# A change to a kernel

A Trainium2 kernel in raw Bass. Each change is traced through the code before it is run; then its result is given, and at the end why.

## The inputs

The reference program's inputs, by name, type and shape:

~~~text
x: float32 [64, 64, 512]
itok_B_0_6: int32 [64]
L0_cond_W: float32 [512, 512]
L0_cond_A: float32 [8, 16, 512]
L0_cond_Bm: float32 [8, 512, 16]
L0_cond_scalings: float32 [8]
L0_ffn_Wsh_up: float32 [2, 512, 256]
L0_ffn_Wsh_down: float32 [2, 256, 512]
L0_ffn_Wrt_up: float32 [16, 512, 256]
L0_ffn_Wrt_down: float32 [16, 256, 512]
L0_ffn_W_router: float32 [512, 16]
~~~

## The kernel

This version passes the check below. Parts that the changes do not touch are left out, as marked.

~~~python
from contextlib import ExitStack
import concourse.bass as bass
# ... lines 3 to 13 stand in the diff
HK = H // P
D = 256
DM = D // P
E_SH, E_RT = 2, 16
K_TOP = 2
# ... lines 19 to 21 left out
CHUNK = 256
NT = CHUNK // P
NB = CHUNK // S
NC = TOK // CHUNK
TT = TOK // P
EM = E_SH * DM
EARLY = 4
LATE = NC - EARLY
NJ = (TOK * K_TOP + E_RT * (P - 1)) // P
# ... lines 31 to 38 stand in the diff
            return ctx.enter_context(nc.sbuf_tensor(name, shape, dt))
        def sem(name):
            return ctx.enter_context(nc.semaphore(name))
        def sems(name, n=2):
            return [sem(f"{name}{s}") for s in range(n)]
        xc_dram = nc.dram_tensor("xc_dram", [TOK, H], F32, kind="Internal").ap()
# ... lines 45 to 61 stand in the diff
            for shape, dt in sizes:
# ... lines 63 to 76 stand in the diff
            return views
        wt, at_, bmt, wr = carve([((HK, H), F32), ((HK, AR), F32), ((H,), F32), ((HK, E_RT), F32)])
        ex, acc0, acc1, pref, past = carve([((TT, E_RT + 1), F32), ((TT, E_RT), F32), ((TT, E_RT), F32),
# ... lines 80 to 88 stand in the diff
        iota_p = sb("iota_p", [P, P], BF16)
        iota_j = sb("iota_j", [P, NJ])
        iota_e = sb("iota_e", [P, E_RT])
# ... lines 92 to 118 left out
        hi_f = sb("hi_f", [P, K_TOP, TT])
        lo_f = sb("lo_f", [P, K_TOP, TT])
        tile_e_f = sb("tile_e_f", [P, NJ])
# ... lines 122 to 127 stand in the diff
        XA, COND, XPOSE, LOGIT = bank[0], bank[1:3], bank[3:5], bank[5]
# ... lines 129 to 135 stand in the diff
        xa_ready, xam_ready = sem("xa_ready"), sem("xam_ready")
        cond_ready, rows_ready = sem("cond_ready"), sem("rows_ready")
        xpose_ready, condT_ready = sem("xpose_ready"), sem("condT_ready")
        rows_stored, condT_stored = sems("rows_stored"), sems("condT_stored")
        logit_ready, logit_copied, best_ready = sem("logit_ready"), sem("logit_copied"), sem("best_ready")
        place_found, top_ready = sem("place_found"), sem("top_ready")
        onehot_ready, prefix_ready = sem("onehot_ready"), sem("prefix_ready")
        shifted_ready, exp_ready = sem("shifted_ready"), sem("exp_ready")
# ... lines 144 to 150 stand in the diff
        r_up_ready, r_gelu_ready = sem("r_up_ready"), sem("r_gelu_ready")
        midT_psum, midT_ready = sem("midT_psum"), sem("midT_ready")
        r_dn_ready, rrow_ready = sem("r_dn_ready"), sem("rrow_ready")
        rrow_stored = sems("rrow_stored")
        c_idx_first, c_idx_ready = sem("c_idx_first"), sem("c_idx_ready")
        c_s_loaded, c_r_loaded = sems("c_s_loaded"), sems("c_r_loaded")
        c_half, c_ready, c_stored = sem("c_half"), sem("c_ready"), sems("c_stored")
        block = ctx.enter_context(nc.Block())
        def flat(ap):
            return ap.rearrange("p k t -> p (k t)")
        def chunk_rows(dram, c):
            return dram[bass.ds(c * CHUNK, CHUNK), :].rearrange("(t p) h -> p t h", p=P)
        def chunk_T(dram, c):
# ... lines 164 to 170 stand in the diff
                sp.dma_start(dst, src).then_inc(w_cond, 16)
            sp.dma_start(sc_col[:], scal).then_inc(w_cond, 16)
# ... lines 173 to 184 stand in the diff
                sp.wait_ge(rows_ready, NT * c + NT)
# ... lines 186 to 217 stand in the diff
                    sp.wait_ge(rrow_ready, j + 1)
                    sp.dma_start(tile_rows(r_dram, j), rrow[s]).then_inc(rrow_stored[s], 16)
            def sum_loads(k, first=False):
                for s in range(2):
                    n = 2 * k + s
                    if not first:
                        sp.wait_ge(c_stored[s], 16 * k)
                    sp.dma_start(c_s[s], tile_rows(s_dram, n)).then_inc(c_s_loaded[s], 16)
            def sum_stores(k):
                for s in range(2):
                    n = 2 * k + s
                    sp.wait_ge(c_ready, n + 1)
                    sp.dma_start(tile_rows(out, n), c_s[s]).then_inc(c_stored[s], 16)
            def late_chunk(i, s, more, first=False):
                k = 2 * i + s - EARLY
                sp.wait_ge(rows_stored[s], 16 * (A_HALF + i - EARLY // 2 + 1))
                sum_loads(k, first)
                shared_chunk(i, s, more)
                sum_stores(k)
            sp.wait_ge(xgT_psum, NJ)
            for s in range(2):
                late_chunk(EARLY // 2, s, True, first=(s == 0))
            with sp.Fori(EARLY // 2 + 1, A_HALF - 1) as i:
# ... lines 241 to 247 stand in the diff
                sum_stores(k)
            for s in range(2):
                sp.wait_ge(c_stored[s], 16 * NC)
        @block.gpsimd
        def _(pool):
# ... lines 253 to 263 left out
            pool.wait_ge(masks, 3)
            nc.gpsimd.affine_select(out=ident[:], in_=ident[:], compare_op=ALU.not_equal, fill=1.0, base=0,
# ... lines 266 to 279 stand in the diff
            def gather(i, s, first):
                j = 2 * i + s
                copied = idx_first if first else idx_ready
                if not first:
                    pool.wait_ge(xgT_psum, j - 1)
                nc.gpsimd.tensor_copy(slot_idx[s][:], tok[:, bass.ds(j, 1)]).then_inc(copied, 1)
# ... lines 286 to 316 left out
            with pool.Fori(EARLY // 2 + 1, A_HALF) as i:
                for s in range(2):
                    gather_back(2 * i + s - EARLY, False)
                    add_x(i, s)
            for k in range(LATE, NC):
# ... lines 322 to 387 stand in the diff
            def link(ins):
                steps[0] += 1
                ins.then_inc(v_step, 1)
                dve.wait_ge(v_step, steps[0])
            dve.wait_ge(w_cond, 6 * 16)
# ... lines 393 to 397 left out
            def mask_xa(c, s):
                dve.wait_ge(xa_ready, c + 1)
                nc.vector.tensor_tensor(
                    xam[s][:].rearrange("p (b t) -> p b t", b=NB), XA[:, 0:CHUNK].rearrange("p (b t) -> p b t", b=NB),
                    mask[:, bass.ds(c * NB, NB)].unsqueeze(2).to_broadcast([P, NB, S]), ALU.mult,
                ).then_inc(xam_ready, 1)
            def cond_T(c, i, s, first=False):
                if not first:
                    dve.wait_ge(condT_stored[s], 16 * i)
                for t in range(NT):
                    dve.wait_ge(xpose_ready, NT * c + t + 1)
                    nc.vector.tensor_copy(hid[s][:, :, t * P:(t + 1) * P],
                                          XPOSE[t][:].rearrange("p (k t) -> p k t", k=HK)).then_inc(condT_ready, 1)
            def top(c, s):
                dve.wait_ge(logit_ready, c + 1)
                nc.vector.tensor_copy(lg_c[s][:], LOGIT[:, 0:NT * E_RT].rearrange("p (t e) -> p t e", t=NT)).then_inc(logit_copied, 1)
                dve.wait_ge(logit_copied, c + 1)
                nc.vector.tensor_copy(lg[:, bass.ds(c * NT, NT), :], lg_c[s][:])
                for t in range(NT):
                    nc.vector.max(best_c[s][:, t, :], lg_c[s][:, t, :]).then_inc(best_ready, 1)
                dve.wait_ge(best_ready, c * NT + NT)
                nc.vector.tensor_copy(best[:, bass.ds(c * NT, NT), :], best_c[s][:, :, 0:K_TOP])
                for t in range(NT):
                    nc.vector.max_index(best_i_c[s][:, t, :], best_c[s][:, t, :], lg_c[s][:, t, :]).then_inc(place_found, 1)
# ... lines 422 to 446 stand in the diff
                                    ALU.subtract).then_inc(shifted_ready, 1)
            for r in range(K_TOP):
# ... lines 449 to 454 stand in the diff
            link(nc.vector.tensor_tensor(gate[:, 1, :], gate[:, 0, :], ex[:, :, E_RT], ALU.mult))
            dve.wait_ge(prefix_ready, 1)
            link(nc.vector.tensor_copy(acc0, TOT[:].rearrange("p (t e) -> p t e", t=TT)))
            src, dst, d = acc0, acc1, 1
            while d < TT:
                nc.vector.tensor_copy(dst[:, 0:d, :], src[:, 0:d, :])
                link(nc.vector.tensor_tensor(dst[:, d:, :], src[:, d:, :], src[:, :TT - d, :], ALU.add))
                src, dst, d = dst, src, 2 * d
# ... lines 463 to 488 left out
            for g in range(NG):
# ... lines 490 to 498 left out
                nc.vector.tensor_scalar(in_val[s][:, :, 1, :], in_tile[s], part_f[:], None,
                                        ALU.mult).then_inc(place_ready, 1)
# ... lines 501 to 531 stand in the diff
            def cond_products(c, i, s, first=False):
                pe.wait_ge(act_loaded[s], 16 * (i + 1))
                if not first:
                    pe.wait_ge(xam_ready, c)
                for k in range(HK):
                    last = mm(XA[:, 0:CHUNK], at_[:, k, :], act_in[s][:, k, :], start=(k == 0), stop=(k == HK - 1))
                last.then_inc(xa_ready, 1)
                for t in range(NT):
                    if not first:
                        pe.wait_ge(rows_ready, NT * c - NT + t + 1)
                    for k in range(HK):
                        last = mm(COND[t][:], act_in[s][:, k, t * P:(t + 1) * P], wt[:, k, :], start=(k == 0), stop=False)
# ... lines 544 to 556 left out
            def router_products(c, s, first=False):
# ... lines 558 to 560 left out
                for t in range(NT):
                    for k in range(HK):
                        last = mm(LOGIT[:, t * E_RT:(t + 1) * E_RT], hid[s][:, k, t * P:(t + 1) * P], wr[:, k, :],
# ... lines 564 to 575 left out
            with pe.Fori(1, A_HALF) as i:
                cond_step(2 * i, i, 0)
# ... lines 578 to 583 stand in the diff
                mm(TOT[:], ones[:], oh_sum[:].rearrange("p t e -> p (t e)"), start=True, stop=True).then_inc(prefix_ready, 1)
            def inversion_products(g):
                pe.wait_ge(place_ready, g + 1)
                for n in range(GRP):
                    last = mm(INV[:, 0:2 * NJ], in_part[g % 2][:, n, :], in_val[g % 2][:, n, :, :].rearrange("p a j -> p (a j)"),
                              start=(g == 0 and n == 0), stop=(g == NG - 1 and n == GRP - 1))
# ... lines 590 to 615 stand in the diff
            shared_up(0, 1)
            shared_down(0, 0, first=True)
# ... lines 618 to 630 left out
            def r_transpose_x(j, i, s, first=False):
# ... lines 632 to 634 left out
                for k in range(HK):
                    last = nc.tensor.transpose(R_XT[s][:, k * P:(k + 1) * P], xg[s][:, k * P:(k + 1) * P], ident[:])
                last.then_inc(xgT_psum, 1)
            def r_up(j, s, first=False):
                e = pe.value_load(tile_e[0:1, bass.ds(j, 1)], min_val=0, max_val=E_RT - 1)
                pe.wait_ge(xgT_ready, j + 1)
# ... lines 641 to 648 stand in the diff
                if not first:
                    pe.wait_ge(midT_ready, j - 1)
                for m in range(DM):
                    last = nc.tensor.transpose(R_MT[s][:, m * P:(m + 1) * P], mid[s][:, m * P:(m + 1) * P], ident[:])
                last.then_inc(midT_psum, 1)
            def r_down(j, s, first=False):
                e = pe.value_load(tile_e[0:1, bass.ds(j, 1)], min_val=0, max_val=E_RT - 1)
                pe.wait_ge(midT_ready, j + 1)
# ... lines 657 to 666 stand in the diff
            r_up(0, 0, first=True)
            r_transpose_x(1, 0, 1, first=True)
# ... lines 669 to 701 left out
def kernel(x, itok_B_0_6, L0_cond_W, L0_cond_A, L0_cond_Bm, L0_cond_scalings, L0_ffn_Wsh_up, L0_ffn_Wsh_down,
# ... lines 703 to 706 left out
    def blocks(w, e, k, n):
        return np.ascontiguousarray(np.asarray(w).reshape(e, k, P, n).transpose(2, 0, 1, 3))
    x = np.asarray(x)
    a = np.asarray(L0_cond_A).reshape(AR, H)
    arrays = {
        "xT": np.ascontiguousarray(x.reshape(NC, CHUNK, HK, P).transpose(0, 3, 2, 1)).reshape(NC, P, HK * CHUNK),
        "x_rows": np.ascontiguousarray(x.reshape(TOK, H)),
        "idx": np.asarray(itok_B_0_6),
        "WT": blocks(np.asarray(L0_cond_W).T, 1, HK, H)[:, 0],
# ... lines 716 to 725 stand in the diff
    nc = bacc.Bacc("TRN2", target_bir_lowering=False, num_devices=1)
    args = [nc.dram_tensor(name, v.shape, mybir.dt.from_np(v.dtype), kind="ExternalInput").ap()
# ... lines 728 to 732 left out
~~~

## The check

Each version is built for the chip and then run in the instruction-level simulator with its race detector on. The run must end, and the outputs must be finite and agree with the reference within bounds. A version can fail by a data race, a semaphore race, a deadlock, NaN or inf, wrong values, a read of memory that it has not written, or a refusal by the build. The simulator fills memory that was never written with NaN and refuses most reads of bytes that still belong to an earlier tile.

## Change 1, to the kernel above

~~~diff
--- before.py
+++ after.py
@@ -3,11 +3,13 @@
 from concourse import mybir
 F32 = mybir.dt.float32
 BF16 = mybir.dt.bfloat16
+F16 = mybir.dt.float16
 I32 = mybir.dt.int32
 U32 = mybir.dt.uint32
 ALU = mybir.AluOpType
 ACT = mybir.ActivationFunctionType
 AX_X = mybir.AxisListType.X
+RMAX = bass.bass_isa.ReduceOp.max
 P = 128
 B, S, H = 64, 64, 512
 TOK = B * S
@@ -31,8 +33,19 @@
 NJ += NJ % 2
 GRP = 8
 NG = TT // GRP * K_TOP
-assert EARLY == 4 and NC % 2 == 0 and NC == E_RT and EM == HK and NG == 2 * EARLY
-def adaln_moe_kernel(nc, xT, x_rows, idx, WT, AT, BmT, scal, sh_up, sh_dn, rt_up, rt_dn, w_r, out):
+WU, WD = HK * D, DM * H
+UP_HI, UP_LO, DN_HI, DN_LO = 0, WU, 2 * WU, 2 * WU + WD
+WE = 2 * (WU + WD)
+SPLITS = 2 * (E_RT + 1)
+A_HALF = NC // 2
+SCALED = SH_UP, SH_DN, RT_UP, RT_DN, C_EARLY, C_ALL = range(6)
+SH_FIRST, SH_REST, ROUTED = range(3)
+EXP_ONE = 1 << 23
+TOP = 14
+BIAS = 127
+HEAD = 2 * (TOP + 1) + H.bit_length() - 1 - (TOP + 1)
+assert EARLY == 4 and EARLY <= A_HALF and NC % 4 == 0 and NC == E_RT and EM == HK and NG == 2 * EARLY
+def adaln_moe_kernel(nc, xT, x_rows, idx, WT, AT, BmT, scal, sh_up, sh_dn, rt_w, w_r, out):
     ctx = ExitStack()
     with ctx:
         def sb(name, shape, dt=F32):
@@ -45,17 +58,22 @@
         xcT_dram = nc.dram_tensor("xcT_dram", [NC, P, HK * CHUNK], F32, kind="Internal").ap()
         s_dram = nc.dram_tensor("s_dram", [TOK, H], F32, kind="Internal").ap()
         r_dram = nc.dram_tensor("r_dram", [NJ * P, H], F32, kind="Internal").ap()
-        shu = sb("shu", [P, E_SH, HK, D])
-        shd = sb("shd", [P, E_SH, DM, H])
-        rtu = sb("rtu", [P, E_RT, HK, D])
-        rtd = sb("rtd", [P, E_RT, DM, H])
+        shw = sb("shw", [P, E_SH, WE], F16)
+        rtw = sb("rtw", [P, E_RT + 1, WE], F16)
+        def arrived(e):
+            return rtw[:, bass.ds(e, 1), :].rearrange("p a n -> p (a n)").bitcast(F32)
+        spare = rtw[:, E_RT, :].bitcast(F32)
+        condT_in = spare[:, 0:HK * CHUNK]
+        xres = spare[:, HK * CHUNK:].rearrange("p (t h) -> p t h", t=NT)
         act_in = [sb(f"act_in{s}", [P, HK, CHUNK]) for s in range(2)]
         rows = [sb(f"rows{s}", [P, NT, H]) for s in range(2)]
         hid = [sb(f"hid{s}", [P, HK, CHUNK]) for s in range(2)]
         xam = [sb(f"xam{s}", [P, CHUNK]) for s in range(2)]
-        xres = [sb(f"xres{s}", [P, NT, H]) for s in range(2)]
-        mid = [sb(f"mid{s}", [P, D]) for s in range(2)]
-        midT = [sb(f"midT{s}", [P, DM, P]) for s in range(2)]
+        actT = [v[:].rearrange("p k t -> p (k t)").bitcast(F16).rearrange("p (a k t) -> p a k t", a=2, k=HK) for v in act_in]
+        hidT = [v[:].rearrange("p k t -> p (k t)").bitcast(F16).rearrange("p (a k t) -> p a k t", a=2, k=EM) for v in hid]
+        tmp = sb("tmp", [P, EM * CHUNK])
+        mid = [tmp[:, s * D:(s + 1) * D] for s in range(2)]
+        midT = [tmp[:, (2 + s) * D:(3 + s) * D].bitcast(F16).rearrange("p (a m t) -> p a m t", a=2, m=DM) for s in range(2)]
         region = sb("region", [P, HK * H + HK * AR + H + HK * E_RT])
         def carve(sizes):
             at, views = 0, []
@@ -63,14 +81,14 @@
                 n = 1
                 for d in shape:
                     n *= d
-                words = n * (2 if dt is BF16 else 4) // 4
+                words = n * (4 if dt is F32 else 2) // 4
                 v = region[:, at:at + words]
                 at += words
                 if dt is not F32:
                     v = v.bitcast(dt)
                 if len(shape) == 2:
                     v = v.rearrange("p (a b) -> p a b", a=shape[0])
-                elif len(shape) == 3:
+                if len(shape) == 3:
                     v = v.rearrange("p (a b c) -> p a b c", a=shape[0], b=shape[1])
                 views.append(v)
             assert at <= HK * H + HK * AR + H + HK * E_RT
@@ -80,9 +98,9 @@
                                             ((TT, E_RT), F32), ((NJ, E_RT), BF16)])
         inv_bufs = carve([((GRP, P), BF16), ((GRP, NJ), BF16), ((GRP, 2, NJ), BF16)] * 2)
         in_part, in_tile, in_val = inv_bufs[0::3], inv_bufs[1::3], inv_bufs[2::3]
-        routed_bufs = carve([((H,), F32), ((HK, P), F32), ((H,), F32)] * 2)
+        routed_bufs = carve([((H,), F32), ((2, HK, P), F16), ((H,), F32)] * 2)
         xg, xgT, rrow = routed_bufs[0::3], routed_bufs[1::3], routed_bufs[2::3]
-        c_s, c_r0, c_r1 = xg, [v.rearrange("p a b -> p (a b)") for v in xgT], rrow
+        c_s, c_r0, c_r1 = carve([((H,), F32)] * 6)[0::3], carve([((H,), F32)] * 6)[1::3], carve([((H,), F32)] * 6)[2::3]
         ident = sb("ident", [P, P])
         lower = sb("lower", [P, P], BF16)
         ones = sb("ones", [P, P], BF16)
@@ -122,6 +140,17 @@
         tile_e = sb("tile_e", [P, NJ], I32)
         tok_f = sb("tok_f", [P, NJ])
         tok = sb("tok", [P, NJ], I32)
+        lot_max = sb("lot_max", [P, 2, E_RT])
+        c_chunk = sb("c_chunk", [P, NC])
+        largest = sb("largest", [P, len(SCALED)])
+        largest_all = sb("largest_all", [P, len(SCALED)])
+        expo = sb("expo", [P, len(SCALED)], I32)
+        neg_expo = sb("neg_expo", [P, len(SCALED)], I32)
+        scale = sb("scale", [P, len(SCALED)], I32)
+        unscale = sb("unscale", [P, len(SCALED)], I32)
+        un_up, to_mid, un_dn = sb("un_up", [P, 3]), sb("to_mid", [P, 3]), sb("un_dn", [P, 3])
+        def col(v, n):
+            return v[:, n:n + 1]
         slot_idx = [sb(f"slot_idx{s}", [P, 1], I32) for s in range(2)]
         row_idx = [sb(f"row_idx{s}", [P, K_TOP], I32) for s in range(2)]
         bank = [ctx.enter_context(nc.psum_tensor(f"bank{i}", [P, 512], F32)) for i in range(8)]
@@ -129,7 +158,15 @@
         PRE, TOT, INV = bank[6], bank[7], bank[0]
         UP, DOWN = bank[1:3], bank[3:5]
         R_XT, R_UP, R_MT, R_DN = [bank[0], bank[5]], bank[6:8], bank[1:3], bank[3:5]
-        w_cond, w_shared, w_routed = sem("w_cond"), sem("w_shared"), sem("w_routed")
+        w_cond, w_shared = sem("w_cond"), sem("w_shared")
+        w_loaded = sems("w_loaded", 4)
+        lot_max_ready, largest_ready, reduced, scale_ready, un_ready = (
+            sem("lot_max_ready"), sem("largest_ready"), sem("reduced"), sem("scale_ready"), sem("un_ready"))
+        w_half, w_split, c_chunk_ready = sem("w_half"), sem("w_split"), sem("c_chunk_ready")
+        condT_loaded, condT_scaled, condT_half, actT_ready = (
+            sem("condT_loaded"), sem("condT_scaled"), sem("condT_half"), sem("actT_ready"))
+        gelu_scaled, hid_half, hid_ready = sem("gelu_scaled"), sem("hid_half"), sem("hid_ready")
+        xgT_half, midT_half = sem("xgT_half"), sem("midT_half")
         iotas, masks, consts = sem("iotas"), sem("masks"), sem("consts")
         v_step = sem("v_step")
         act_loaded, act_used = sems("act_loaded"), sem("act_used")
@@ -144,7 +181,7 @@
         place_ready, place_used, sorted_ready = sem("place_ready"), sem("place_used"), sem("sorted_ready")
         up_ready, gelu_ready = sem("up_ready"), sem("gelu_ready")
         down_ready, shared_ready = sem("down_ready"), sem("shared_ready")
-        x_loaded, sum_ready = sems("x_loaded"), sem("sum_ready")
+        x_loaded, sum_ready = sem("x_loaded"), sem("sum_ready")
         idx_first, idx_ready = sem("idx_first"), sem("idx_ready")
         xg_loaded = sems("xg_loaded")
         xgT_psum, xgT_ready = sem("xgT_psum"), sem("xgT_ready")
@@ -164,7 +201,24 @@
             return dram[bass.ds(c, 1)].rearrange("a p n -> p (a n)")
         def tile_rows(dram, n):
             return dram[bass.ds(n * P, P), :]
-        A_HALF = NC // 2
+        def parts(eng, prog, hi, lo, src, half, n, done):
+            eng.tensor_copy(hi, src).then_inc(half, 1)
+            prog.wait_ge(half, n)
+            eng.tensor_tensor(lo, src, hi, ALU.subtract).then_inc(done, 1)
+        def condT_of(first):
+            return tmp[:] if first else condT_in
+        def split_condT(eng, prog, c, s, first=False):
+            prog.wait_ge(condT_scaled, c + 1)
+            if not first:
+                prog.wait_ge(up_ready, EM * c - EM)
+            parts(eng, prog, actT[s][:, 0], actT[s][:, 1], condT_of(isinstance(c, int) and c == 0).rearrange("p (k t) -> p k t", k=HK),
+                  condT_half, c + 1, actT_ready)
+        def split_hid(eng, prog, c, s, first=False):
+            prog.wait_ge(gelu_scaled, c + 1)
+            if not first:
+                prog.wait_ge(down_ready, NT * c - NT)
+            parts(eng, prog, hidT[s][:, 0], hidT[s][:, 1], tmp[:].rearrange("p (k t) -> p k t", k=EM),
+                  hid_half, c + 1, hid_ready)
         @block.sync
         def _(sp):
             for dst, src in ((at_, AT), (wt, WT), (bmt, BmT), (wr, w_r)):
@@ -173,12 +227,12 @@
             sp.dma_start(idx_b[:], idx.partition_broadcast(P)).then_inc(w_cond, 16)
             for c in range(2):
                 sp.dma_start(flat(act_in[c][:]), chunk_T(xT, c)).then_inc(act_loaded[c], 16)
-            sp.dma_start(shu[:], sh_up).then_inc(w_shared, 16)
-            sp.dma_start(shd[:], sh_dn).then_inc(w_shared, 16)
+            sp.dma_start(arrived(0), sh_up).then_inc(w_shared, 16)
+            sp.dma_start(spare, sh_dn).then_inc(w_shared, 16)
+            for r in range(4):
+                sp.dma_start(arrived(r + 1), rt_w[:, r, :]).then_inc(w_loaded[r], 16)
             def cond_chunk(i, s, more):
                 c = 2 * i + s
-                sp.dma_start(rtu[:, bass.ds(c, 1)], rt_up[:, bass.ds(c, 1)]).then_inc(w_routed, 16)
-                sp.dma_start(rtd[:, bass.ds(c, 1)], rt_dn[:, bass.ds(c, 1)]).then_inc(w_routed, 16)
                 if more:
                     sp.wait_ge(act_used, c + 1)
                     sp.dma_start(flat(act_in[s][:]), chunk_T(xT, c + 2)).then_inc(act_loaded[s], 16)
@@ -186,32 +240,42 @@
                 sp.dma_start(chunk_rows(xc_dram, c), rows[s][:]).then_inc(rows_stored[s], 16)
                 sp.wait_ge(condT_ready, NT * c + NT)
                 sp.dma_start(chunk_T(xcT_dram, c), flat(hid[s][:])).then_inc(condT_stored[s], 16)
-            with sp.Fori(0, A_HALF - 1) as i:
+            with sp.Fori(0, E_RT // 4 - 1) as i:
                 for s in range(2):
                     cond_chunk(i, s, True)
+                    sp.wait_ge(w_split, 2)
+                    for r in (2 * s, 2 * s + 1):
+                        n = 4 * i + r
+                        sp.wait_ge(lot_max_ready, n + 1)
+                        sp.dma_start(arrived(n + 5), rt_w[:, bass.ds(n + 4, 1), :].rearrange("p a n -> p (a n)")).then_inc(w_loaded[r], 16)
+            with sp.Fori(E_RT // 4 - 1, A_HALF - 1) as i:
+                for s in range(2):
+                    cond_chunk(i, s, True)
+            sp.wait_ge(condT_stored[0], 16)
+            sp.dma_start(condT_of(True), chunk_T(xcT_dram, 0)).then_inc(condT_loaded, 16)
             for s in range(2):
                 cond_chunk(A_HALF - 1, s, False)
-            def load_condT(c, s):
-                sp.dma_start(flat(act_in[s][:]), chunk_T(xcT_dram, c)).then_inc(act_loaded[s], 16)
-            def load_x(c, s):
-                sp.dma_start(xres[s][:], chunk_rows(x_rows, c)).then_inc(x_loaded[s], 16)
+            def load_condT(c):
+                sp.dma_start(condT_in, chunk_T(xcT_dram, c)).then_inc(condT_loaded, 16)
+            def load_x(c):
+                sp.dma_start(xres, chunk_rows(x_rows, c)).then_inc(x_loaded, 16)
+            sp.wait_ge(w_split, SPLITS)
             for s in range(2):
-                load_x(s, s)
-                sp.wait_ge(act_used, NC)
                 sp.wait_ge(condT_stored[s], 16 * A_HALF)
-                load_condT(s, s)
-            def shared_chunk(i, s, more):
+            sp.wait_ge(condT_scaled, 1)
+            load_condT(1)
+            load_x(0)
+            def shared_chunk(i, s, more, first=False):
                 c = 2 * i + s
-                if more:
-                    sp.wait_ge(up_ready, EM * c + EM)
-                    load_condT(c + 2, s)
+                if more and not first:
+                    sp.wait_ge(actT_ready, c + 1)
+                    load_condT(c + 1)
                 sp.wait_ge(sum_ready, c + 1)
                 sp.dma_start(chunk_rows(s_dram, c), rows[s][:]).then_inc(rows_stored[s], 16)
                 if more:
-                    load_x(c + 2, s)
-            with sp.Fori(0, EARLY // 2) as i:
-                for s in range(2):
-                    shared_chunk(i, s, True)
+                    load_x(c + 1)
+            for c in range(EARLY):
+                shared_chunk(c // 2, c % 2, True, first=(c == 0))
             with sp.Fori(0, NJ // 2) as i:
                 for s in range(2):
                     j = 2 * i + s
@@ -241,7 +305,7 @@
                 for s in range(2):
                     late_chunk(i, s, True)
             for s in range(2):
-                late_chunk(A_HALF - 1, s, False)
+                late_chunk(A_HALF - 1, s, s == 0)
             for k in range(LATE, NC):
                 sp.wait_ge(rows_stored[k % 2], 16 * (A_HALF + k // 2 + 1))
                 sum_loads(k)
@@ -266,14 +330,27 @@
                                     pattern=[[-1, P]], channel_multiplier=1).then_inc(consts, 1)
             nc.gpsimd.affine_select(out=lower[:], in_=lower[:], compare_op=ALU.is_gt, fill=0.0, base=0,
                                     pattern=[[1, P]], channel_multiplier=-1).then_inc(consts, 1)
+            def reduce_max(n, a, b):
+                pool.wait_ge(largest_ready, n)
+                nc.gpsimd.partition_all_reduce(largest_all[:, a:b], largest[:, a:b], P, RMAX).then_inc(reduced, 1)
+            reduce_max(1, SH_UP, RT_UP)
+            reduce_max(2, RT_UP, C_ALL)
             def add_x(i, s):
                 c = 2 * i + s
                 pool.wait_ge(shared_ready, NT * c + NT)
-                pool.wait_ge(x_loaded[s], 16 * (i + 1))
-                nc.gpsimd.tensor_tensor(rows[s][:], rows[s][:], xres[s][:], ALU.add).then_inc(sum_ready, 1)
-            with pool.Fori(0, EARLY // 2) as i:
-                for s in range(2):
-                    add_x(i, s)
+                pool.wait_ge(x_loaded, 16 * (c + 1))
+                nc.gpsimd.tensor_tensor(rows[s][:], rows[s][:], xres, ALU.add).then_inc(sum_ready, 1)
+            for c in range(EARLY + 2):
+                if c < 2:
+                    pool.wait_ge(act_used, NC - 1 + c)
+                if c <= EARLY:
+                    split_condT(nc.gpsimd, pool, c, c % 2, first=c < 2)
+                if c == 1:
+                    reduce_max(3, C_ALL, C_ALL + 1)
+                if 1 <= c <= EARLY:
+                    split_hid(nc.gpsimd, pool, c - 1, (c - 1) % 2, first=c < 3)
+                if c >= 2:
+                    add_x((c - 2) // 2, c % 2)
             pool.wait_ge(sorted_ready, 1)
             for s in range(2):
                 pool.wait_ge(rows_stored[s], 16 * A_HALF)
@@ -322,66 +399,117 @@
                 gather_back(k, False)
         @block.scalar
         def _(act):
+            def high(dst, src, n):
+                nc.scalar.activation(dst, src, ACT.Copy, scale=col(scale, n).bitcast(F32)).then_inc(w_half, 1)
+            def high_routed(e):
+                act.wait_ge(w_split, 2 * e + 1)
+                high(rtw[:, bass.ds(e, 1), UP_HI:UP_HI + WU].rearrange("p a n -> p (a n)"), arrived(e + 1)[:, 0:WU], RT_UP)
+                act.wait_ge(w_split, 2 * e + 2)
+                high(rtw[:, bass.ds(e, 1), DN_HI:DN_HI + WD].rearrange("p a n -> p (a n)"), arrived(e + 1)[:, WU:], RT_DN)
+            def scale_condT(c, n=C_ALL):
+                act.wait_ge(condT_loaded, 16 * (c + 1))
+                v = condT_of(isinstance(c, int) and c == 0)
+                nc.scalar.activation(v, v, ACT.Copy, scale=col(scale, n).bitcast(F32)).then_inc(condT_scaled, 1)
             def cond_rows(i, s, first=False):
                 c = 2 * i + s
                 if not first:
                     act.wait_ge(rows_stored[s], 16 * i)
+                    act.wait_ge(c_chunk_ready, c - 1)
                 for t in range(NT):
                     act.wait_ge(cond_ready, NT * c + t + 1)
                     nc.scalar.copy(rows[s][:, t, :], COND[t][:]).then_inc(rows_ready, 1)
-            for s in range(2):
-                cond_rows(0, s, first=True)
-            with act.Fori(1, A_HALF) as i:
-                for s in range(2):
-                    cond_rows(i, s)
+            cond_rows(0, 0, first=True)
+            cond_rows(0, 1, first=True)
+            act.wait_ge(scale_ready, 1)
+            high(shw[:, :, UP_HI:UP_HI + WU], arrived(0).rearrange("p (e n) -> p e n", e=E_SH), SH_UP)
+            high(shw[:, :, DN_HI:DN_HI + WD], spare.rearrange("p (e n) -> p e n", e=E_SH), SH_DN)
+            cond_rows(1, 0)
+            with act.Fori(1, A_HALF // 2) as i:
+                cond_rows(i, 1)
+                cond_rows(i + 1, 0)
+            act.wait_ge(scale_ready, 2)
+            with act.Fori(A_HALF // 2, A_HALF - 1) as i:
+                cond_rows(i, 1)
+                for n in range(2):
+                    high_routed(4 * i - NC + n)
+                cond_rows(i + 1, 0)
+                for n in range(2):
+                    high_routed(4 * i - NC + 2 + n)
+            scale_condT(0, C_EARLY)
+            cond_rows(A_HALF - 1, 1)
+            for n in range(4):
+                high_routed(E_RT - 4 + n)
             act.wait_ge(shifted_ready, 1)
             nc.scalar.activation(ex, ex, ACT.Exp).then_inc(exp_ready, 1)
-            def gelus(i, s):
-                c = 2 * i + s
+            def gelus(c, n=SH_REST, first=False):
+                if not first:
+                    act.wait_ge(hid_ready, c)
                 for em in range(EM):
                     act.wait_ge(up_ready, EM * c + em + 1)
-                    nc.scalar.activation(hid[s][:, em, :], UP[em % 2][:, 0:CHUNK], ACT.Gelu).then_inc(gelu_ready, 1)
-            def shared_rows(i, s):
+                    nc.scalar.activation(tmp[:, em * CHUNK:(em + 1) * CHUNK], UP[em % 2][:, 0:CHUNK], ACT.Gelu,
+                                         scale=col(un_up, n)).then_inc(gelu_ready, 1)
+                act.wait_ge(gelu_ready, EM * c + EM)
+                nc.scalar.activation(tmp[:], tmp[:], ACT.Copy, scale=col(to_mid, n)).then_inc(gelu_scaled, 1)
+            def shared_rows(i, s, n=SH_REST):
                 c = 2 * i + s
                 act.wait_ge(rows_stored[s], 16 * (A_HALF + i))
                 for t in range(NT):
                     act.wait_ge(down_ready, NT * c + t + 1)
-                    nc.scalar.copy(rows[s][:, t, :], DOWN[t][:]).then_inc(shared_ready, 1)
-            def shared_phase(i0, i1):
-                gelus(i0, 0)
-                with act.Fori(i0, i1 - 1) as i:
-                    gelus(i, 1)
-                    shared_rows(i, 0)
-                    gelus(i + 1, 0)
-                    shared_rows(i, 1)
-                gelus(i1 - 1, 1)
-                shared_rows(i1 - 1, 0)
-                shared_rows(i1 - 1, 1)
-            for s in range(2):
-                act.wait_ge(condT_stored[s], 16 * A_HALF)
-            shared_phase(0, EARLY // 2)
+                    nc.scalar.activation(rows[s][:, t, :], DOWN[t][:], ACT.Copy, scale=col(un_dn, n)).then_inc(shared_ready, 1)
+            act.wait_ge(un_ready, 1)
+            scale_condT(1, C_EARLY)
+            act.wait_ge(actT_ready, 1)
+            gelus(0, SH_FIRST, first=True)
+            for c in range(1, EARLY):
+                if c + 1 == EARLY:
+                    act.wait_ge(un_ready, 3)
+                scale_condT(c + 1, C_EARLY if c + 1 < EARLY else C_ALL)
+                gelus(c, SH_FIRST)
+                shared_rows((c - 1) // 2, (c - 1) % 2, SH_FIRST)
+            shared_rows((EARLY - 1) // 2, (EARLY - 1) % 2, SH_FIRST)
             def r_gelu(j, s):
                 act.wait_ge(r_up_ready, j + 1)
-                nc.scalar.activation(mid[s][:], R_UP[s][:, 0:D], ACT.Gelu).then_inc(r_gelu_ready, 1)
+                nc.scalar.activation(mid[s], R_UP[s][:, 0:D], ACT.Gelu, scale=col(un_up, ROUTED)).then_inc(r_gelu_ready, 1)
+            def r_high(j, s):
+                act.wait_ge(xgT_psum, j + 1)
+                nc.scalar.activation(xgT[s][:, 0], R_XT[s][:].rearrange("p (k t) -> p k t", k=HK), ACT.Copy,
+                                     scale=col(scale, C_ALL).bitcast(F32)).then_inc(xgT_half, 1)
             def r_rows(j, i, s, first=False):
                 if not first:
                     act.wait_ge(rrow_stored[s], 16 * i)
                 act.wait_ge(r_dn_ready, j + 1)
-                nc.scalar.copy(rrow[s], R_DN[s][:]).then_inc(rrow_ready, 1)
+                nc.scalar.activation(rrow[s], R_DN[s][:], ACT.Copy, scale=col(un_dn, ROUTED)).then_inc(rrow_ready, 1)
+            r_high(0, 0)
             r_gelu(0, 0)
+            r_high(1, 1)
             r_gelu(1, 1)
+            r_high(2, 0)
             r_rows(0, 0, 0, first=True)
             r_gelu(2, 0)
+            r_high(3, 1)
             r_rows(1, 0, 1, first=True)
             with act.Fori(1, NJ // 2 - 1) as i:
                 r_gelu(2 * i + 1, 1)
+                r_high(2 * i + 2, 0)
                 r_rows(2 * i, i, 0)
                 r_gelu(2 * i + 2, 0)
+                r_high(2 * i + 3, 1)
                 r_rows(2 * i + 1, i, 1)
             r_gelu(NJ - 1, 1)
             r_rows(NJ - 2, NJ // 2 - 1, 0)
             r_rows(NJ - 1, NJ // 2 - 1, 1)
-            shared_phase(EARLY // 2, A_HALF)
+            scale_condT(EARLY + 1)
+            gelus(EARLY)
+            with act.Fori(EARLY // 2, A_HALF - 1) as i:
+                scale_condT(2 * i + 2)
+                gelus(2 * i + 1)
+                shared_rows(i, 0)
+                scale_condT(2 * i + 3)
+                gelus(2 * i + 2)
+                shared_rows(i, 1)
+            gelus(NC - 1)
+            shared_rows(A_HALF - 1, 0)
+            shared_rows(A_HALF - 1, 1)
         @block.vector
         def _(dve):
             steps = [0]
@@ -422,25 +550,90 @@
                 dve.wait_ge(place_found, c * NT + NT)
                 nc.vector.tensor_copy(chosen[:, :, bass.ds(c * NT, NT)],
                                       best_i_c[s][:, :, 0:K_TOP].rearrange("p t r -> p r t")).then_inc(top_ready, 1)
+            def row_max(c, s):
+                dve.wait_ge(rows_ready, NT * c + NT)
+                nc.vector.tensor_reduce(c_chunk[:, bass.ds(c, 1)], rows[s][:].rearrange("p t h -> p (t h)"), AX_X, ALU.max,
+                                        apply_absolute_value=True).then_inc(c_chunk_ready, 1)
+            def lot_maxima(c, i, s):
+                for r in (2 * s, 2 * s + 1):
+                    e = 4 * i + r
+                    dve.wait_ge(w_loaded[r], 16 * (i + 1))
+                    nc.vector.tensor_reduce(lot_max[:, :, bass.ds(e, 1)].rearrange("p u a -> p (u a)"),
+                                            arrived(e + 1).rearrange("p (u n) -> p u n", u=2), AX_X, ALU.max,
+                                            apply_absolute_value=True).then_inc(lot_max_ready, 1)
+            def scales(n, a, b):
+                dve.wait_ge(reduced, n)
+                link(nc.vector.tensor_scalar(expo[:, a:b], largest_all[:, a:b].bitcast(I32), 255 * EXP_ONE, None, ALU.bitwise_and))
+                link(nc.vector.tensor_scalar(neg_expo[:, a:b], expo[:, a:b], float(30 * EXP_ONE), -1.0, ALU.max, ALU.mult))
+                link(nc.vector.tensor_scalar(unscale[:, a:b], neg_expo[:, a:b], -1.0, float(-TOP * EXP_ONE), ALU.mult, ALU.add))
+                nc.vector.tensor_scalar(scale[:, a:b], neg_expo[:, a:b], float((TOP + 2 * BIAS) * EXP_ONE), None,
+                                        ALU.add).then_inc(scale_ready, 1)
+            def result_scales(n, c, up, dn):
+                link(nc.vector.tensor_tensor(col(un_up, n), col(unscale, c).bitcast(F32), col(unscale, up).bitcast(F32), ALU.mult))
+                nc.vector.tensor_scalar(col(to_mid, n).bitcast(I32), col(un_up, n).bitcast(I32), -1.0,
+                                        float((2 * BIAS - HEAD) * EXP_ONE), ALU.mult, ALU.add)
+                nc.vector.scalar_tensor_tensor(col(un_dn, n), col(un_up, n), float(1 << HEAD), col(unscale, dn).bitcast(F32),
+                                               ALU.mult, ALU.mult).then_inc(un_ready, 1)
+            def low(dst, src, n, hi, half):
+                dve.wait_ge(w_half, half)
+                nc.vector.scalar_tensor_tensor(dst, src, col(scale, n).bitcast(F32), hi, ALU.mult, ALU.subtract).then_inc(w_split, 1)
+            def low_routed(e):
+                def part(at):
+                    return rtw[:, bass.ds(e, 1), at:at + WU].rearrange("p a n -> p (a n)")
+                low(part(UP_LO), arrived(e + 1)[:, 0:WU], RT_UP, part(UP_HI), 2 * e + 3)
+                low(part(DN_LO), arrived(e + 1)[:, WU:], RT_DN, part(DN_HI), 2 * e + 4)
             mask_xa(0, 0)
+            dve.wait_ge(w_shared, 2 * 16)
+            nc.vector.tensor_reduce(col(largest, SH_UP), arrived(0), AX_X, ALU.max, apply_absolute_value=True)
+            nc.vector.tensor_reduce(col(largest, SH_DN), spare, AX_X, ALU.max,
+                                    apply_absolute_value=True).then_inc(largest_ready, 1)
             mask_xa(1, 1)
             cond_T(0, 0, 0, first=True)
             top(0, 0)
+            row_max(0, 0)
+            scales(1, SH_UP, RT_UP)
+            low(shw[:, :, UP_LO:UP_LO + WU], arrived(0).rearrange("p (e n) -> p e n", e=E_SH), SH_UP, shw[:, :, UP_HI:UP_HI + WU], 1)
+            low(shw[:, :, DN_LO:DN_LO + WD], spare.rearrange("p (e n) -> p e n", e=E_SH), SH_DN, shw[:, :, DN_HI:DN_HI + WD], 2)
+            lot_maxima(0, 0, 0)
             mask_xa(2, 0)
             cond_T(1, 0, 1, first=True)
             top(1, 1)
-            with dve.Fori(1, A_HALF - 1) as i:
-                mask_xa(2 * i + 1, 1)
-                cond_T(2 * i, i, 0)
-                top(2 * i, 0)
-                mask_xa(2 * i + 2, 0)
-                cond_T(2 * i + 1, i, 1)
-                top(2 * i + 1, 1)
+            row_max(1, 1)
+            lot_maxima(1, 0, 1)
+            with dve.Fori(1, A_HALF // 2) as i:
+                for s in range(2):
+                    c = 2 * i + s
+                    mask_xa(c + 1, 1 - s)
+                    cond_T(c, i, s)
+                    top(c, s)
+                    row_max(c, s)
+                    lot_maxima(c, i, s)
+            dve.wait_ge(c_chunk_ready, A_HALF)
+            dve.wait_ge(lot_max_ready, E_RT)
+            nc.vector.tensor_reduce(largest[:, RT_UP:RT_DN + 1], lot_max[:], AX_X, ALU.max)
+            nc.vector.tensor_reduce(col(largest, C_EARLY), c_chunk[:, 0:A_HALF], AX_X, ALU.max).then_inc(largest_ready, 1)
+            scales(2, RT_UP, C_ALL)
+            result_scales(SH_FIRST, C_EARLY, SH_UP, SH_DN)
+            with dve.Fori(A_HALF // 2, A_HALF - 1) as i:
+                for s in range(2):
+                    c = 2 * i + s
+                    mask_xa(c + 1, 1 - s)
+                    cond_T(c, i, s)
+                    top(c, s)
+                    row_max(c, s)
+                    for n in range(2):
+                        low_routed(2 * c - NC + n)
             mask_xa(NC - 1, 1)
             cond_T(NC - 2, A_HALF - 1, 0)
             top(NC - 2, 0)
+            row_max(NC - 2, 0)
+            for n in range(2):
+                low_routed(E_RT - 4 + n)
             cond_T(NC - 1, A_HALF - 1, 1)
             top(NC - 1, 1)
+            row_max(NC - 1, 1)
+            dve.wait_ge(c_chunk_ready, NC)
+            nc.vector.tensor_reduce(col(largest, C_ALL), c_chunk[:], AX_X, ALU.max).then_inc(largest_ready, 1)
             dve.wait_ge(top_ready, NC)
             nc.vector.tensor_tensor(ex[:, :, 0:E_RT], lg[:], best[:, :, 0:1].to_broadcast([P, TT, E_RT]), ALU.subtract)
             nc.vector.tensor_tensor(ex[:, :, E_RT:E_RT + 1], best[:, :, 1:2], best[:, :, 0:1],
@@ -449,6 +642,11 @@
                 link(nc.vector.tensor_tensor(oh[r][:], iota_e[:].unsqueeze(1).to_broadcast([P, TT, E_RT]),
                                              chosen[:, r, :].unsqueeze(2).to_broadcast([P, TT, E_RT]), ALU.is_equal))
             nc.vector.tensor_tensor(oh_sum[:], oh[0][:], oh[1][:], ALU.add).then_inc(onehot_ready, 1)
+            for n in range(2, 4):
+                low_routed(E_RT - 4 + n)
+            scales(3, C_ALL, C_ALL + 1)
+            result_scales(SH_REST, C_ALL, SH_UP, SH_DN)
+            result_scales(ROUTED, C_ALL, RT_UP, RT_DN)
             dve.wait_ge(exp_ready, 1)
             link(nc.vector.tensor_reduce(zsum[:], ex[:, :, 0:E_RT], AX_X, ALU.add))
             link(nc.vector.reciprocal(gate[:, 0, :], zsum[:]))
@@ -501,31 +699,51 @@
             dve.wait_ge(place_used, NG)
             link(nc.vector.tensor_scalar(tok_f[:], INV[:, 0:NJ], float(P), None, ALU.mult))
             nc.vector.tensor_tensor(tok[:], tok_f[:], INV[:, NJ:2 * NJ], ALU.add).then_inc(sorted_ready, 1)
-            def copy_xgT(j, s):
-                dve.wait_ge(xgT_psum, j + 1)
-                nc.vector.tensor_copy(xgT[s], R_XT[s][:].rearrange("p (k t) -> p k t", k=HK)).then_inc(xgT_ready, 1)
-            def copy_midT(j, s):
+            def low_xgT(j, s):
+                dve.wait_ge(xgT_half, j + 1)
+                nc.vector.scalar_tensor_tensor(xgT[s][:, 1], R_XT[s][:].rearrange("p (k t) -> p k t", k=HK),
+                                               col(scale, C_ALL).bitcast(F32), xgT[s][:, 0], ALU.mult, ALU.subtract).then_inc(xgT_ready, 1)
+            def split_midT(j, s):
                 dve.wait_ge(midT_psum, j + 1)
-                nc.vector.tensor_copy(midT[s][:], R_MT[s][:, 0:D].rearrange("p (m t) -> p m t", m=DM)).then_inc(midT_ready, 1)
-            copy_xgT(0, 0)
+                src = R_MT[s][:, 0:D].rearrange("p (m t) -> p m t", m=DM)
+                nc.vector.tensor_scalar(midT[s][:, 0], src, col(to_mid, ROUTED), None, ALU.mult).then_inc(midT_half, 1)
+                dve.wait_ge(midT_half, j + 1)
+                nc.vector.scalar_tensor_tensor(midT[s][:, 1], src, col(to_mid, ROUTED), midT[s][:, 0],
+                                               ALU.mult, ALU.subtract).then_inc(midT_ready, 1)
+            low_xgT(0, 0)
             with dve.Fori(0, NJ // 2 - 1) as i:
-                copy_xgT(2 * i + 1, 1)
-                copy_midT(2 * i, 0)
-                copy_xgT(2 * i + 2, 0)
-                copy_midT(2 * i + 1, 1)
-            copy_xgT(NJ - 1, 1)
-            copy_midT(NJ - 2, 0)
-            copy_midT(NJ - 1, 1)
-            with dve.Fori(0, TT // 2) as i:
-                for s in range(2):
-                    n = 2 * i + s
-                    dve.wait_ge(c_s_loaded[s], 16 * (i + 1))
-                    dve.wait_ge(c_r_loaded[s], K_TOP * 16 * (i + 1))
+                low_xgT(2 * i + 1, 1)
+                split_midT(2 * i, 0)
+                low_xgT(2 * i + 2, 0)
+                split_midT(2 * i + 1, 1)
+            low_xgT(NJ - 1, 1)
+            split_midT(NJ - 2, 0)
+            split_midT(NJ - 1, 1)
+            def sums(k):
+                for s in range(2):
+                    n = 2 * k + s
+                    dve.wait_ge(c_s_loaded[s], 16 * (k + 1))
+                    dve.wait_ge(c_r_loaded[s], K_TOP * 16 * (k + 1))
                     nc.vector.scalar_tensor_tensor(c_s[s], c_r0[s], gate[:, 0, bass.ds(n, 1)], c_s[s],
                                                    ALU.mult, ALU.add).then_inc(c_half, 1)
                     dve.wait_ge(c_half, n + 1)
                     nc.vector.scalar_tensor_tensor(c_s[s], c_r1[s], gate[:, 1, bass.ds(n, 1)], c_s[s],
                                                    ALU.mult, ALU.add).then_inc(c_ready, 1)
+            split_condT(nc.vector, dve, EARLY + 1, 1)
+            split_hid(nc.vector, dve, EARLY, 0)
+            sums(0)
+            with dve.Fori(EARLY // 2, A_HALF - 1) as i:
+                c = 2 * i + 1
+                split_condT(nc.vector, dve, c + 1, 0)
+                split_hid(nc.vector, dve, c, 1)
+                sums(c - EARLY)
+                split_condT(nc.vector, dve, c + 2, 1)
+                split_hid(nc.vector, dve, c + 1, 0)
+                sums(c + 1 - EARLY)
+            split_hid(nc.vector, dve, NC - 1, 1)
+            sums(LATE - 1)
+            with dve.Fori(LATE, NC) as k:
+                sums(k)
         @block.tensor
         def _(pe):
             mm = nc.tensor.matmul
@@ -578,6 +796,7 @@
                 cond_step(2 * i + 1, i, 1)
             cond_transposes(NC - 1, 1)
             router_products(NC - 1, 1)
+            PASSES = ((0, 0), (0, 1), (1, 0))
             def prefix_products():
                 pe.wait_ge(onehot_ready, 1)
                 mm(PRE[:], lower[:], oh_sum[:].rearrange("p t e -> p (t e)"), start=True, stop=True)
@@ -590,26 +809,30 @@
                 last.then_inc(place_used, 1)
             def shared_up(i, s, first=False):
                 c = 2 * i + s
-                pe.wait_ge(act_loaded[s], 16 * (A_HALF + i + 1))
+                pe.wait_ge(actT_ready, c + 1)
                 for em in range(EM):
                     e, m = em // DM, em % DM
                     if not (first and em < 2):
                         pe.wait_ge(gelu_ready, EM * c + em - 1)
                     for k in range(HK):
-                        last = mm(UP[em % 2][:, 0:CHUNK], shu[:, e, k, m * P:(m + 1) * P], act_in[s][:, k, :],
-                                  start=(k == 0), stop=(k == HK - 1))
+                        for n, (wp, xp) in enumerate(PASSES):
+                            w0 = (UP_HI, UP_LO)[wp] + k * D + m * P
+                            last = mm(UP[em % 2][:, 0:CHUNK], shw[:, e, w0:w0 + P], actT[s][:, xp, k, :],
+                                      start=(k == 0 and n == 0), stop=(k == HK - 1 and n == 2))
                     last.then_inc(up_ready, 1)
             def shared_down(i, s, first=False):
                 c = 2 * i + s
-                pe.wait_ge(gelu_ready, EM * c + EM)
+                pe.wait_ge(hid_ready, c + 1)
                 for t in range(NT):
                     if not first:
                         pe.wait_ge(shared_ready, NT * c - NT + t + 1)
                     for em in range(EM):
-                        last = mm(DOWN[t][:], hid[s][:, em, t * P:(t + 1) * P], shd[:, em // DM, em % DM, :],
-                                  start=(em == 0), stop=(em == EM - 1))
+                        for n, (xp, wp) in enumerate(PASSES):
+                            w0 = (DN_HI, DN_LO)[wp] + em % DM * H
+                            last = mm(DOWN[t][:], hidT[s][:, xp, em, t * P:(t + 1) * P], shw[:, em // DM, w0:w0 + H],
+                                      start=(em == 0 and n == 0), stop=(em == EM - 1 and n == 2))
                     last.then_inc(down_ready, 1)
-            pe.wait_ge(w_shared, 2 * 16)
+            pe.wait_ge(w_split, 2)
             pe.wait_ge(rows_ready, TT)
             shared_up(0, 0, first=True)
             prefix_products()
@@ -641,8 +864,10 @@
                 if not first:
                     pe.wait_ge(r_gelu_ready, j - 1)
                 for k in range(HK):
-                    last = mm(R_UP[s][:, 0:D], xgT[s][:, k, :], rtu[:, bass.ds(e, 1), k, :].rearrange("p a d -> p (a d)"),
-                              start=(k == 0), stop=(k == HK - 1))
+                    for n, (xp, wp) in enumerate(PASSES):
+                        w0 = (UP_HI, UP_LO)[wp] + k * D
+                        last = mm(R_UP[s][:, 0:D], xgT[s][:, xp, k, :], rtw[:, bass.ds(e, 1), w0:w0 + D].rearrange("p a d -> p (a d)"),
+                                  start=(k == 0 and n == 0), stop=(k == HK - 1 and n == 2))
                 last.then_inc(r_up_ready, 1)
             def r_transpose_mid(j, s, first=False):
                 pe.wait_ge(r_gelu_ready, j + 1)
@@ -657,10 +882,12 @@
                 if not first:
                     pe.wait_ge(rrow_ready, j - 1)
                 for m in range(DM):
-                    last = mm(R_DN[s][:], midT[s][:, m, :], rtd[:, bass.ds(e, 1), m, :].rearrange("p a h -> p (a h)"),
-                              start=(m == 0), stop=(m == DM - 1))
+                    for n, (xp, wp) in enumerate(PASSES):
+                        w0 = (DN_HI, DN_LO)[wp] + m * H
+                        last = mm(R_DN[s][:], midT[s][:, xp, m, :], rtw[:, bass.ds(e, 1), w0:w0 + H].rearrange("p a h -> p (a h)"),
+                                  start=(m == 0 and n == 0), stop=(m == DM - 1 and n == 2))
                 last.then_inc(r_dn_ready, 1)
-            pe.wait_ge(w_routed, 2 * E_RT * 16)
+            pe.wait_ge(w_split, SPLITS)
             pe.wait_ge(sorted_ready, 1)
             pe.wait_ge(shared_ready, NT * EARLY)
             r_transpose_x(0, 0, 0, first=True)
@@ -716,10 +943,10 @@
         "AT": blocks(a.T, 1, HK, AR)[:, 0],
         "BmT": np.ascontiguousarray(np.asarray(L0_cond_Bm).transpose(0, 2, 1)).reshape(AR, H),
         "scal": np.repeat(np.asarray(L0_cond_scalings), RANK).reshape(AR, 1),
-        "sh_up": blocks(L0_ffn_Wsh_up, E_SH, HK, D),
-        "sh_dn": blocks(L0_ffn_Wsh_down, E_SH, DM, H),
-        "rt_up": blocks(L0_ffn_Wrt_up, E_RT, HK, D),
-        "rt_dn": blocks(L0_ffn_Wrt_down, E_RT, DM, H),
+        "sh_up": blocks(L0_ffn_Wsh_up, E_SH, HK, D).reshape(P, E_SH * WU),
+        "sh_dn": blocks(L0_ffn_Wsh_down, E_SH, DM, H).reshape(P, E_SH * WD),
+        "rt_w": np.concatenate([blocks(L0_ffn_Wrt_up, E_RT, HK, D).reshape(P, E_RT, WU),
+                                blocks(L0_ffn_Wrt_down, E_RT, DM, H).reshape(P, E_RT, WD)], axis=2),
         "w_r": blocks(L0_ffn_W_router, 1, HK, E_RT)[:, 0],
     }
     arrays = {name: np.ascontiguousarray(v) for name, v in arrays.items()}
~~~

### Trace

1. Hunks in order.
- F16, RMAX and layout constants: WU = WD = 1024, WE = 4096, SPLITS = 34, HEAD = 24.
- `shw` and `rtw` (17 slots of 4096 F16) replace four F32 weight tensors. `spare` is slot 16, holding `condT_in` and `xres`.
- `actT` and `hidT` alias `act_in` and `hid`. `tmp` holds `mid` and `midT`. `xgT` becomes F16 pairs.
- Scale tiles and new semaphores are added. `xres` and `x_loaded` become single.
- Helpers `parts`, `split_condT` and `split_hid` appear.
- SP: staged expert loads, one condT buffer, new `shared_chunk`.
- Pool: three partition reductions and the early splits.
- ACT: high halves, condT scaling, scaled gelus and rows.
- DVE: maxima, scales, low halves, late splits.
- PE: three passes per product, new waits. Host: packed weights.

2. Space. Removed per partition: 65536 + 65536 + 8192 + 8192 + 8192 (`xres`) + 2048 + 2048 = 159744 bytes. Added: `shw` 16384 + `rtw` 139264 + `tmp` 4096 = 159744 bytes. The scale tiles add a few hundred bytes. Growth is small; no total is taken here.

3. Does the in-place expert split overwrite a source? Expert e arrives as F32 in slot e+1 and is written as F16 in slot e. UP_HI and UP_LO are F16 elements 0..2047, or F32 words 0..1023, which is the up source of expert e-1. `act.wait_ge(w_split, 2 * e + 1)` is the count after two shared lows and the up low of e-1. The down part waits for `2 * e + 2`. For e = 0, slot 0 holds the shared up weights, freed at `w_split` 1. For e = 15 the source is slot 16, and `w_split` ends at 2 + 32 = 34 = SPLITS. This closes.

4. Do the expert loads overwrite anything? The first four go to slots 1..4. The loop has i = 0..2, n = 0..11, with targets 5..16. Slot 16 held the shared down weights, and `sp.wait_ge(w_split, 2)` covers them. Each `w_loaded[r]` has one load in flight, because load n+4 waits for `lot_max_ready` n+1. This closes.

5. Can the condition phase lock? ACT takes chunks 0 and 1, then waits for `scale_ready` 1. DVE reaches `scales(1...)` after `top(0,0)` and `row_max(0,0)`, which need nothing later from ACT. Pool's first reduction waits only for `largest_ready` 1. Middle trip, i = 4: ACT does rows 9, highs 0 and 1, rows 10, highs 2 and 3. DVE at c = 8 does mask 9, then lows 0 and 1. High 1 needs `w_split` 3 from low 0, and low 0 needs `w_half` 3 from high 0, so they alternate forward. `cond_rows` for c waits for `c_chunk_ready` c-1, the maximum of chunk c-2 in the same slot. At the end, high 15 waits for low 14, which DVE issues after `onehot_ready` and before `scales(3...)`. This closes.

6. Do the scales overflow F16? The scale's exponent field is 268 - E, so the largest scaled magnitude stays below 2^15. A scaled up sum is at most 2^(15+15+9) = 2^39, and `to_mid` divides by 2^24 in that scale, giving at most 2^15. `un_dn` restores 2^24. The exponent arithmetic uses multiples of 2^23 with few significant bits, which fp32 carries exactly. Values look sound.

7. Is `hid` free when `split_hid` first writes it? ACT's `condT_stored` wait is removed. SP waits for `condT_stored[s], 16 * A_HALF` before `load_condT(1)`; ACT waits for that load in `scale_condT(1, ...)`, before `gelus(0, ...)` and `gelu_scaled` 1. The chain replaces the removed wait.

8. First condT loads. SP loads chunk 0 into `tmp` after `condT_stored[0]` 16: `condT_loaded` = 16. After `w_split` 34 and `condT_scaled` 1 it issues `load_condT(1)`: `condT_loaded` = 32. ACT has by then passed high 15, so this is reached. ACT scales chunk 1 (`condT_scaled` = 2), Pool splits chunks 0 and 1, and ACT runs `gelus(0)`.

9. Who loads chunk 2? The only line is in `shared_chunk`: `if more and not first:` then `sp.wait_ge(actT_ready, c + 1)` and `load_condT(c + 1)`. With c = 0, `first` is true and nothing is loaded. SP goes straight to `sp.wait_ge(sum_ready, c + 1)`, that is 1. Chunk 2 is loaded only in the call with c = 1, behind that wait in SP's program.

10. What yields `sum_ready` 1? Pool's `add_x(0, 0)`, in the trip c = 2. It stands after `split_condT(nc.gpsimd, pool, 2, 0, ...)`, whose first line there is `prog.wait_ge(condT_scaled, c + 1)`, that is 3. `add_x` also waits for `shared_ready` 2.

11. What yields `condT_scaled` 3 and `shared_ready` 2? ACT, after `gelus(0)`, enters `for c in range(1, EARLY)` with c = 1: `scale_condT(2, C_EARLY)`, `gelus(1)`, then `shared_rows(0, 0)`. `scale_condT(2)` starts with `act.wait_ge(condT_loaded, 16 * (c + 1))` = 48. The count is 32.

12. Can anything break the ring? SP waits for `sum_ready` 1 from Pool; Pool waits for `condT_scaled` 3 from ACT; ACT waits for `condT_loaded` 48, whose next increment is behind SP's wait. All `load_condT` sites are printed: chunk 1 before the loop, then c + 1 in each trip. No DVE or PE line increments `condT_loaded`, `condT_scaled` or `sum_ready`. Even without Pool's order the ring holds, since `shared_ready` for chunk 0 also comes after `scale_condT(2)` on ACT. It does not depend on timing.

13. Does the late phase share the fault? ACT does scale 5, gelus 4, scale 6, gelus 5, then `shared_rows` of 4. SP at chunk 4 loads chunk 5, then waits for `sum_ready` 5, which needs `shared_rows` of 4, behind scale 6, whose load is in SP's chunk 5. The same ring again, one chunk too short in look-ahead.

14. Remaining places. PE's three passes start only at `k == 0 and n == 0` and stop only at the last pass. `xgT` and `midT` have high and low filled before `xgT_ready` and `midT_ready`. The low writes wait for their half semaphores.

15. Weighing. No earlier race, overflow or unwritten read was found up to the shared phase; the int immediate of the `bitwise_and` and the all-reduce rest on the builder. The certain fault is the ring at chunk 2: SP on `sum_ready` 1, Pool on `condT_scaled` 3, ACT on `condT_loaded` 48. The forecast is that the run stops there without finishing.

Verdict before the run: it deadlocks (chance of passing: 4 in 100).

### Result

The version deadlocked.

~~~text
DeadlockException: Deadlock detected!
simulate(): machine quiescent with 53 timeline(s) still parked — deadlock:
  core 0 I-1193: parked on SemWait { wait: SyncWait { sync_type: semaphore, id: 114, ant_name: Some("condT_loaded"), wait_mode: sem_ge_imm, wait_value: Some(48), wait_reg: None }, receive_overhead_ns: 8 }
  core 0 I-2215: parked on SemWait { wait: SyncWait { sync_type: semaphore, id: 150, ant_name: Some("place_used"), wait_mode: sem_ge_imm, wait_value: Some(1), wait_reg: None }, receive_overhead_ns: 7 }
[cut]
~~~

## Trying a fix

Steps 9 to 12 found this fault. The printed park on `condT_loaded` 48 is ACT's `scale_condT(2, C_EARLY)`; the load behind it stands after SP's wait for `sum_ready` 1. Step 13 names the late repeat. Both need chunk c + 2 loaded before chunk c's sum. The message is cut after `place_used`.

~~~diff
--- before.py
+++ after.py
@@ -266,9 +266,9 @@
             load_condT(1)
             load_x(0)
-            def shared_chunk(i, s, more, first=False):
+            def shared_chunk(i, s, more):
                 c = 2 * i + s
-                if more and not first:
-                    sp.wait_ge(actT_ready, c + 1)
-                    load_condT(c + 1)
+                if not isinstance(c, int) or c + 2 < NC:
+                    sp.wait_ge(actT_ready, c + 2)
+                    load_condT(c + 2)
                 sp.wait_ge(sum_ready, c + 1)
                 sp.dma_start(chunk_rows(s_dram, c), rows[s][:]).then_inc(rows_stored[s], 16)
@@ -276,5 +276,5 @@
                     load_x(c + 1)
             for c in range(EARLY):
-                shared_chunk(c // 2, c % 2, True, first=(c == 0))
+                shared_chunk(c // 2, c % 2, True)
             with sp.Fori(0, NJ // 2) as i:
                 for s in range(2):
~~~

Calls 0 to 13 load chunks 2 to 15, so every chunk is loaded once. `actT_ready` c + 2 says that chunk c + 1 has left `condT_in`, and its split comes before `add_x` of c. Late, the split of c + 1 follows only `sums(c - 5)`, whose loads were already issued. The `x` loads stay as they were. The main risk is a second fault in the routed or late phase, which has not run yet, or in PE's left-out order. Chance of passing: 82 in 100.

The patched version passed the check.

In the patched code, calls 0 to 13 issue the load of chunk c + 2 before the wait for chunk c's sum, and the pass shows that both phases now run to their end; the patched version was not run on a chip. No run tested the late part alone. The patch cures the fault and keeps the single `condT_in`. "follows only `sums(c - 5)`" is false: on DVE, from c = 5 on, the split of c + 1 also follows `split_hid` of c - 1, and for c = 4 it follows no `sums`.

## Why change 1 failed

The rule is in the code: each engine's instruction stream stops at an unmet `wait_ge`, so a load that stands behind a wait must not be needed for that wait to be met.

Before the change, two `act_in` buffers were filled ahead, and `load_condT(c + 2, s)` stood before the wait for `sum_ready`.

A chip would hang too: the Trainium skill's page "Debugging Trainium Hangs" names unsatisfiable semaphore waits as a cause.

The trace in hindsight. The verdict before the run was right. Steps 8 to 12 decided it. Step 14 is false in part: "start only at `k == 0 and n == 0`" holds for the up products, while the down products start at `em == 0 and n == 0` and `m == 0 and n == 0`. The deadlock does not depend on it. Step 12's "then c + 1 in each trip" is also too wide: the first trip loads nothing, as step 9 says, and the ring stands on that. Step 13's second ring, `sum_ready` 5 behind the scaling of chunk 6, follows from the code but was not reached by the failing run. The patched version lacks it, because its call for chunk 4 loads chunk 6 before that wait. The doubts in step 15 about the `bitwise_and` immediate and the all-reduce are settled for the builder, since the lines stayed and the patched version passed.

To carry over. When a double-buffered load becomes single-buffered and its consumer runs ahead of the result, write down which load each consumer needs before the result that the loading queue waits for, and check that this load is issued before that wait, in the first trip and again where a later phase restarts.
